# A change to a kernel

A Trainium2 kernel in Tile. Each change is traced through the code before it is run; then its result is given, and at the end why.

## The inputs

The reference program's inputs, by name, type and shape:

~~~text
x: float32 [12500, 16]
src: int32 [412500]
dst: int32 [412500]
edge_attr_8: float32 [412500, 8]
edge_weight: float32 [412500]
node_vec1: float32 [12500, 1]
L0_gnn_W_msg_tp: float32 [16, 8, 16]
L0_gnn_W_msg_lin: float32 [16, 16]
L0_gnn_W_upd_tp: float32 [16, 16, 16]
L0_gnn_W_upd_lin: float32 [16, 16]
L1_gnn_weight_matrix: float32 [8, 16, 16]
L1_gnn_bias: float32 [16]
L2_gnn_node_enc_w0: float32 [16, 64]
L2_gnn_node_enc_b0: float32 [64]
L2_gnn_node_enc_w1: float32 [64, 64]
L2_gnn_node_enc_b1: float32 [64]
L2_gnn_node_enc_g: float32 [64]
L2_gnn_node_enc_beta: float32 [64]
L2_gnn_edge_enc_w0: float32 [8, 64]
L2_gnn_edge_enc_b0: float32 [64]
L2_gnn_edge_enc_w1: float32 [64, 64]
L2_gnn_edge_enc_b1: float32 [64]
L2_gnn_edge_enc_g: float32 [64]
L2_gnn_edge_enc_beta: float32 [64]
L2_gnn_edge_blk_w0: float32 [2, 192, 64]
L2_gnn_edge_blk_b0: float32 [2, 64]
L2_gnn_edge_blk_w1: float32 [2, 64, 64]
L2_gnn_edge_blk_b1: float32 [2, 64]
L2_gnn_edge_blk_g: float32 [2, 64]
L2_gnn_edge_blk_beta: float32 [2, 64]
L2_gnn_node_blk_w0: float32 [2, 128, 64]
L2_gnn_node_blk_b0: float32 [2, 64]
L2_gnn_node_blk_w1: float32 [2, 64, 64]
L2_gnn_node_blk_b1: float32 [2, 64]
L2_gnn_node_blk_g: float32 [2, 64]
L2_gnn_node_blk_beta: float32 [2, 64]
L2_gnn_dec_w0: float32 [64, 64]
L2_gnn_dec_b0: float32 [64]
L2_gnn_dec_w1: float32 [64, 16]
L2_gnn_dec_b1: float32 [16]
L3_gnn_W1: float32 [32, 16]
L3_gnn_b1: float32 [32]
L3_gnn_W2: float32 [16, 32]
L3_gnn_b2: float32 [16]
~~~

## The kernel

This version passes the check below. Parts that the changes do not touch are left out, as marked.

~~~python
import math
from contextlib import ExitStack, contextmanager
import concourse.bass as bass
import concourse.tile as tile
from concourse import bass_isa, mybir
from concourse.bass import ds
from concourse.bass_types import dram_disjoint_views
from concourse.masks import make_identity
from concourse._compat import with_exitstack
F32 = mybir.dt.float32
BF16 = mybir.dt.bfloat16
I32 = mybir.dt.int32
# ... lines 13 to 16 left out
P = 128
# ... lines 18 to 32 left out
PG = 7
SG = 49
PARTS = [(0, 16), (16, 16), (32, TO)]
LAG = 5
# ... lines 37 to 40 left out
def tile_gnn(ctx: ExitStack, tc: tile.TileContext, a: dict, out: bass.AP):
    nc = tc.nc
    v, sc, pe, gp, sp = nc.vector, nc.scalar, nc.tensor, nc.gpsimd, nc.sync
# ... lines 44 to 50 left out
    consts = ctx.enter_context(tc.tile_pool(name="consts", bufs=1))
# ... lines 52 to 54 left out
    def banks(**bufs):
        with tc.tile_pool(name="psum", bufs=1, space=bass.MemoryType.PSUM) as pool:
# ... lines 57 to 60 left out
    def bank(tag):
        pool, bufs = now[0]
        return pool.tile([P, 512], F32, name=tag, bufs=bufs[tag])
    ident = consts.tile([P, P], F32, name="ident")
    make_identity(nc, ident)
    iota_row = consts.tile([P, P], F32, name="iota_row")
    gp.iota(iota_row, pattern=[[1, P]], base=0, channel_multiplier=0,
            allow_small_or_imprecise_dtypes=True)
    spare_row = consts.tile([P, 1], F32, name="spare_row")
    gp.iota(spare_row, pattern=[[0, 1]], base=NP, channel_multiplier=1,
            allow_small_or_imprecise_dtypes=True)
    earlier = consts.tile([P, P], F32, name="earlier")
# ... lines 73 to 75 left out
    iota_bf = consts.tile([P, P], BF16, name="iota_bf")
    v.tensor_copy(iota_bf, iota_row)
    iota_col = consts.tile([P, 1], F32, name="iota_col")
    gp.iota(iota_col, pattern=[[0, 1]], base=0, channel_multiplier=1, allow_small_or_imprecise_dtypes=True)
    minus_col = consts.tile([P, 1], F32, name="minus_col")
    v.tensor_scalar(minus_col, iota_col, -1.0, None, op0=ALU.mult)
    one_col = consts.tile([P, 1], F32, name="one_col")
    v.memset(one_col, 1.0)
    ones_r = consts.tile([P, P], BF16, name="ones_r")
    v.memset(ones_r, 0.0)
    v.memset(ones_r[0:3, :], 1.0)
    sel16 = consts.tile([P, 16], F32, name="sel16")
# ... lines 88 to 90 left out
    ones3 = consts.tile([3, P], BF16, name="ones3")
# ... lines 92 to 94 left out
    def load_w(name, src, rows, cols):
        t = consts.tile([rows, cols], F32, name=name)
        sp.dma_start(t, src)
        return t
    def load_b(name, src, n):
        t = consts.tile([P, n], F32, name=name)
        sp.dma_start(t, row_bc(src, n))
        return t
    def center(t, n):
        m = consts.tile([t.shape[0], 1], F32, name="row_mean", bufs=2)
# ... lines 105 to 107 left out
    def pair_diag(name, src, centered):
        d = consts.tile([P, P], F32, name=name)
        two = consts.tile([P, 64], F32, name=name + "_2")
# ... lines 111 to 118 left out
    def bias_rows(name, src, centered):
        b = consts.tile([3, 64], F32, name=name + "_f")
# ... lines 121 to 123 left out
        part = consts.tile([3, 3, 64], BF16, name=name + "_p")
        back = consts.tile([3, 64], F32, name=name + "_b")
        acc = consts.tile([3, 64], F32, name=name + "_a")
        for k in range(3):
            v.tensor_copy(part[:, k, :], b)
            v.tensor_copy(back, part[:, k, :])
            v.tensor_sub(b, b, back)
            if k == 0:
                v.tensor_scalar(acc, back, ident[0:3, 0:1], None, op0=ALU.mult)
            else:
                v.scalar_tensor_tensor(acc, back, ident[0:3, k:k + 1], acc, op0=ALU.mult, op1=ALU.add)
        r = consts.tile([P, 8, 64], BF16, name=name)
        v.memset(r, 0.0)
        v.tensor_copy(r[0:3], acc[:, None, :].to_broadcast([3, 8, 64]))
        return r.rearrange("p t f -> p (t f)")
    def rsqrt(y, s, n, pool, scale, eps):
        t = pool.tile([P, n], F32, name="rs_t")
        v.tensor_scalar(s, s, scale, eps, op0=ALU.mult, op1=ALU.add)
        v.tensor_single_scalar(t.bitcast(I32), s.bitcast(I32), 1, op=ALU.arith_shift_right)
        v.tensor_scalar(y.bitcast(I32), t.bitcast(I32), -1.0, float(RSQRT_SEED), op0=ALU.mult, op1=ALU.add)
        v.tensor_scalar(s, s, -0.5, None, op0=ALU.mult)
        for _ in range(3):
            v.tensor_mul(t, y, y)
            v.tensor_mul(t, t, s)
            v.scalar_tensor_tensor(y, t, 1.5, y, op0=ALU.add, op1=ALU.mult)
    def bc_last(t, n):
        return t[:, :, None].to_broadcast([t.shape[0], t.shape[1], n])
    def bc_mid(t, m):
        return t[:, None, :].to_broadcast([t.shape[0], m, t.shape[1]])
    wmsg = load_w("wmsg", a["L0_gnn_W_msg_tp"].rearrange("i j h -> i (j h)"), 16, 128)
    v.tensor_scalar(wmsg, wmsg, 1.0 / math.sqrt(16 * 8), None, op0=ALU.mult)
    wmsg_hj = consts.tile([16, 128], F32, name="wmsg_hj")
    v.tensor_copy(wmsg_hj.rearrange("i (h j) -> i h j", h=16), wmsg.rearrange("i (j h) -> i h j", j=8))
    wml = load_w("wml", a["L0_gnn_W_msg_lin"], 16, 16)
    v.tensor_scalar(wml, wml, 0.25, None, op0=ALU.mult)
    wupd = load_w("wupd", a["L0_gnn_W_upd_tp"].rearrange("i h k -> i (h k)"), 16, 256)
    v.tensor_scalar(wupd, wupd, 1.0 / 16.0, None, op0=ALU.mult)
    wul = load_w("wul", a["L0_gnn_W_upd_lin"], 16, 16)
    v.tensor_scalar(wul, wul, 0.25, None, op0=ALU.mult)
    w1t = load_w("w1t", a["L1_w_iao"], 16, 128)
    w1c = consts.tile([P, 16], F32, name="w1c")
    for j in range(8):
        sp.dma_start(w1c[16 * j:16 * j + 16, :], a["L1_w_iao"][:, 16 * j:16 * j + 16])
    b1_l1 = load_b("b1_l1", a["L1_gnn_bias"], 16)
    p2 = "L2_gnn_"
    ne_w0 = load_w("ne_w0", a[p2 + "node_enc_w0"], 16, 64)
    ne_b0 = load_b("ne_b0", a[p2 + "node_enc_b0"], 64)
    ne_w1 = load_w("ne_w1", a[p2 + "node_enc_w1"], 64, 64)
    center(ne_w1, 64)
    ne_b1 = load_b("ne_b1", a[p2 + "node_enc_b1"], 64)
    center(ne_b1, 64)
    ne_g = load_b("ne_g", a[p2 + "node_enc_g"], 64)
    ne_be = load_b("ne_be", a[p2 + "node_enc_beta"], 64)
    ee_w0 = consts.tile([P, 8, 64], F32, name="ee_w0")
    v.memset(ee_w0, 0.0)
    for t in range(TS):
        sp.dma_start(ee_w0[8 * t:8 * t + 8, t % 8, :], a[p2 + "edge_enc_w0"])
    ee_w0 = ee_w0.rearrange("p t f -> p (t f)")
    ec_w0 = consts.tile([P, 8, 64], F32, name="ec_w0")
    v.memset(ec_w0, 0.0)
    for t in range(8):
        sp.dma_start(ec_w0[WORDS * t:WORDS * t + 8, t, :], a[p2 + "edge_enc_w0"])
        sp.dma_start(ec_w0[WORDS * t + W_ONE:WORDS * t + W_ONE + 1, t, :], row_bc(a[p2 + "edge_enc_b0"], 64, 1))
    ec_w0 = ec_w0.rearrange("p t f -> p (t f)")
    ee_b0 = bias_rows("ee_b0", a[p2 + "edge_enc_b0"], False)
    ee_w1 = pair_diag("ee_w1", a[p2 + "edge_enc_w1"], True)
    ee_b1 = bias_rows("ee_b1", a[p2 + "edge_enc_b1"], True)
    ee_g = load_b("ee_g", a[p2 + "edge_enc_g"], 64)
    ee_be = load_b("ee_be", a[p2 + "edge_enc_beta"], 64)
    def twice(name, src):
        t = consts.tile([P, 1], F32, name=name)
        for k in range(2):
            sp.dma_start(t[64 * k:64 * k + 64, :], bass.AP(tensor=src.tensor, offset=src.offset, ap=[[1, 64], [1, 1]]))
        return t
    ee_g2 = twice("ee_g2", a[p2 + "edge_enc_g"])
    ee_be2 = twice("ee_be2", a[p2 + "edge_enc_beta"])
    eb, nb = [], []
    for s in range(2):
        w0, f = a[p2 + "edge_blk_w0"][s], {}
        f["w0e"] = pair_diag(f"eb_w0e{s}", w0[0:64, :], False)
        f["w0sd"] = consts.tile([64, 128], F32, name=f"eb_w0sd{s}")
        sp.dma_start(f["w0sd"][:, 0:64], w0[64:128, :])
# ... lines 206 to 211 stand in the diff
        f["g2"] = twice(f"eb_g2{s}", a[p2 + "edge_blk_g"][s])
        eb.append(f)
        f = {}
        f["w0"] = load_w(f"nb_w0{s}", a[p2 + "node_blk_w0"][s], 128, 64)
        f["b0"] = load_b(f"nb_b0{s}", a[p2 + "node_blk_b0"][s], 64)
        f["w1"] = load_w(f"nb_w1{s}", a[p2 + "node_blk_w1"][s], 64, 64)
        center(f["w1"], 64)
        f["b1"] = load_b(f"nb_b1{s}", a[p2 + "node_blk_b1"][s], 64)
        center(f["b1"], 64)
        f["g"] = load_b(f"nb_g{s}", a[p2 + "node_blk_g"][s], 64)
        f["be"] = load_b(f"nb_be{s}", a[p2 + "node_blk_beta"][s], 64)
        nb.append(f)
    eb[0]["sum_be"], eb[1]["sum_be"] = consts.tile([P, 64], F32, name="sum_be"), eb[1]["be"]
    v.tensor_add(eb[0]["sum_be"], eb[0]["be"], ee_be)
    be0 = twice("eb_be2", a[p2 + "edge_blk_beta"][0])
    be_w0e = consts.tile([P, 64], F32, name="be_w0e")
    with banks(**usual):
        pb0 = bank("pa")
        pe.matmul(pb0[:, 0:64], lhsT=be0[0:64, :].to_broadcast([64, P]), rhs=eb[1]["w0e"][0:64, 0:64], start=True,
                  stop=True)
        v.tensor_copy(be_w0e, pb0[:, 0:64])
    dec_w0 = load_w("dec_w0", a[p2 + "dec_w0"], 64, 64)
    dec_b0 = load_b("dec_b0", a[p2 + "dec_b0"], 64)
    dec_w1 = load_w("dec_w1", a[p2 + "dec_w1"], 64, 16)
    dec_b1 = load_b("dec_b1", a[p2 + "dec_b1"], 16)
    gw1 = load_w("gw1", a["L3_w1_t"], 16, 32)
    gb1 = load_b("gb1", a["L3_gnn_b1"], 32)
    gw2 = load_w("gw2", a["L3_w2_t"], 32, 16)
    gb2 = load_b("gb2", a["L3_gnn_b2"], 16)
    t_msg = dram.tile([NP, 128], F32, name="t_msg")
    t_l1 = dram.tile([NP, 128], F32, name="t_l1")
    t_src = [dram.tile([NP, 64], F32, name=f"t_src{s}") for s in range(2)]
    t_dst = [dram.tile([NP, 64], F32, name=f"t_dst{s}") for s in range(2)]
    t_gc = [dram.tile([NP, 16], F32, name=f"t_gc{s}") for s in range(2)]
    g_l0 = [dram.tile([NP + P, 16], F32, name=f"g_l0{r}") for r in range(REP)]
    g_l1 = dram.tile([NP + P, 17], F32, name="g_l1")
    g_l2 = [dram.tile([NP + P, 64], F32, name=f"g_l2{s}") for s in range(2)]
    g_gc = [dram.tile([NP + P, 16], F32, name=f"g_gc{s}") for s in range(2)]
    e_keep = dram.tile([NB, P, TS * 64], F32, name="e_keep")
    cells = nc.dram_tensor("cells", [ND * RM + SG * TL * P, WORDS], F32).ap()
    t_h = dram.tile([NP, 16], F32, name="t_h")
    g_e = dram.tile([NP, 64], F32, name="g_e")
    e_feat = [dram.tile([ND // 2, P, TT * P], F32, name=f"e_feat{s}") for s in range(2)]
    t_node = dram.tile([NP, 64], F32, name="t_node")
    slot_lo = nc.dram_tensor("slot_lo", [ND, 2 * TT * P], U8).ap()
    t_acc = dram.tile([NP, 16], F32, name="t_acc")
    m_over = dram.tile([ND, P, TO * 16], F32, name="m_over")
    def rows(t):
        return t[0:NP, :].rearrange("(p c) d -> p c d", c=C)
    X = keep.tile([P, C, 16], F32, name="X")
    H = keep.tile([P, C, 16], F32, name="H")
    DIS = keep.tile([P, C], F32, name="DIS")
    sp.dma_start(X, a["x"].rearrange("(p c) d -> p c d", c=C))
    with tc.tile_pool(name="prep", bufs=1) as wk:
        zero = wk.tile([P, (C + 1) * 64], F32, name="zero")
        v.memset(zero, 0.0)
        for t in [*g_l0, g_l1, *g_l2, *g_gc, t_acc]:
            sp.dma_start(t.rearrange("(p c) d -> p (c d)", p=P), zero[:, :t.shape[0] // P * t.shape[1]])
    cells_i = keep.tile([1, 1], I32, name="cells_i")
    est_i = keep.tile([1, P], I32, name="est_i")
    tall = keep.tile([P, 2], F32, name="tall")
    deg = keep.tile([P, ND], F32, name="deg")
    cur = keep.tile([P, 1], F32, name="cur")
    def window_starts(wk):
        n = NB * TS
        di = wk.tile([P, n], I32, name="ws_di")
        sp.dma_start(di, a["dst"].rearrange("(p j) -> p j", p=P))
        v.tensor_single_scalar(di, di, 7, op=ALU.arith_shift_right)
        df = wk.tile([P, n], F32, name="ws_df")
        v.tensor_copy(df, di)
        est = wk.tile([P, P], F32, name="ws_est")
        part = wk.tile([P, P], F32, name="ws_part")
        hit = wk.tile([P, n], F32, name="ws_hit")
        at = wk.tile([P, 4], F32, name="ws_at")
        num = wk.tile([P, 4], F32, name="ws_num")
        v.memset(est, 0.0)
        for j in range(4):
            v.tensor_scalar(at[:, j:j + 1], df[:, 0:1], float(j), None, op0=ALU.add)
            v.tensor_scalar(hit, df, at[:, j:j + 1], None, op0=ALU.is_equal)
            v.tensor_reduce(num[:, j:j + 1], hit, AX.X, ALU.add)
# ... lines 292 to 300 left out
    def sort_edges():
        with tc.tile_pool(name="ws", bufs=1) as wk:
            window_starts(wk)
        with tc.tile_pool(name="so1", bufs=1) as one, tc.tile_pool(name="so", bufs=2) as ed, \
# ... lines 305 to 317 left out
            k["before"] = one.tile([P, TL, TL], F32, name="before")
# ... lines 319 to 328 left out
            acc = [bank("acc") for _ in range(4)]
            for b in acc:
                pe.matmul(b, lhsT=nought[:, 0:P], rhs=nought, start=True, stop=True, skip_group_check=True)
# ... lines 332 to 336 left out
            k["ps"] = bank("po")
            k["pc"] = bank("pc")
            v.tensor_copy(k["pc"][:, 0:P], iota_row)
            et = mybir.EngineType
            with tc.For_i(0, ND, SG) as i, tc.manual_schedule(engines={et.PE, et.DVE, et.Activation, et.SP}):
                ws = [Window(i, g, k, ed) for g in range(SG)]
                ws[0].load()
                for g in range(SG + LAG):
# ... lines 345 to 356 left out
                    old, new = at(LAG), at(0)
# ... lines 358 to 364 left out
                    for w in new:
# ... lines 366 to 372 left out
                    for w in new:
# ... lines 374 to 379 left out
                    for w in new:
# ... lines 381 to 408 left out
    class Window:
# ... lines 410 to 443 left out
        def count(self):
            ps = self.k["ps"]
            for o, w in (0, self.k["tri"]), (2 * P, self.k["ones_bf"]):
                for t in range(0, TL, 2):
                    n = min(2, TL - t)
                    pe.matmul(ps[:, o:o + n * P], lhsT=w, rhs=self.ohs[:, t:t + n, :].rearrange("p t s -> p (t s)"),
                              start=o + t == 0, stop=o > 0 and t == TL - 1, skip_group_check=True)
# ... lines 451 to 471 left out
            v.tensor_tensor(eq, eq, self.k["before"], ALU.mult)
# ... lines 473 to 518 left out
        def slot_rows(self):
            pt = bank("pl")
# ... lines 521 to 536 left out
        def gather(self, *chunks):
            for i in chunks:
                t0, k = CHUNKS[i]
                self.got[i] = pl = bank("pl")
                for t in range(k):
                    o = (t0 + t) % 16 * P
                    pe.matmul(pl[:, t * P:(t + 1) * P], lhsT=self.hots[t0 // 16][:, o:o + P], rhs=self.win, start=True,
                              stop=True, skip_group_check=True)
# ... lines 545 to 556 left out
        def message(self, i):
# ... lines 558 to 560 left out
            if t0 < TC:
                for q in range(4):
                    r = slice(CAP * q, CAP * (q + 1))
# ... lines 564 to 568 left out
        def to_sources(self, acc):
            for t in range(TC):
                o = t % 8 * 64
                pe.matmul(acc[t // 8][0:C, o:o + 64], lhsT=self.hot[:, t, :],
                          rhs=self.k["parted"][self.g % 2][:, t, :, :].rearrange("p q f -> p (q f)"),
                          start=False, stop=True, skip_group_check=True)
    def node_linear(src, win, w, wout, wk, take):
        k0 = min(4, 512 // wout)
        for c in range(0, C, k0):
            k = min(k0, C - c)
            pt = bank("pt")
# ... lines 580 to 583 left out
            po = bank("po")
# ... lines 585 to 588 left out
    def biased(dst, b, then=None):
        def take(c, k, ps):
            v.tensor_tensor(dst[:, c:c + k, :], ps, bc_mid(b, k), ALU.add)
            if then is not None:
                sc.activation(dst[:, c:c + k, :], dst[:, c:c + k, :], then)
# ... lines 594 to 617 left out
    class Adding:
        def __init__(self, tables, idx, vals, n, w, ed, first=0):
            self.tables, self.idx, self.vals, self.n, self.w, self.ed, self.first = tables, idx, vals, n, w, ed, first
        def compare(self):
# ... lines 622 to 624 left out
            same = self.same = ed.tile([P, n, P], F32, name="same")
            for t0 in range(0, n, 4):
                k = min(4, n - t0)
                pt = bank("pt")
# ... lines 629 to 643 left out
        def sums(self):
# ... lines 645 to 647 left out
            for t0 in range(0, n, m):
                k = min(m, n - t0)
                po = bank("po")
# ... lines 651 to 670 left out
    def run_blocks(body):
        with tc.tile_pool(name="ed", bufs=2) as ed:
            with tc.For_i(0, NB, 1) as i:
                body(Block(i, ed))
    class Block:
        def __init__(self, at, ed):
            self.at, self.ed = at, ed
        def tile(self, name, shape, dtype=F32, bufs=None):
            return self.ed.tile([P, *shape], dtype, name=name, bufs=bufs)
# ... lines 680 to 699 left out
        def pairs_to_features(self, name, x):
            xt = self.tile(name, [8, P], bufs=1)
            for hf in range(2):
                pt = bank("pt")
# ... lines 704 to 709 left out
        def linear(self, xt, w, bias):
            banks = []
            for hf in range(2):
                po = bank("po")
                pe.matmul(po, lhsT=ones3, rhs=bias[0:3, :], start=True, stop=False, skip_group_check=True)
                for j in range(4):
                    pe.matmul(po[:, j * P:(j + 1) * P], lhsT=xt[:, 4 * hf + j, :], rhs=w,
                              start=False, stop=j == 3, skip_group_check=True)
                banks.append(po)
            return banks
        def norm(self, banks, g):
# ... lines 721 to 727 left out
            for hf in range(2):
                o = slice(8 * hf, 8 * hf + 8)
# ... lines 730 to 752 left out
    def l2_block(s):
        def body(b):
# ... lines 755 to 758 left out
            if s == 0:
                ea = b.load("ea", ea_v, [TS * 8])
                pt = bank("pt")
# ... lines 762 to 765 left out
                for hf in range(2):
                    k = slice(64 * hf, 64 * hf + 64)
                    po = bank("po")
                    pe.matmul(po, lhsT=ones3, rhs=ee_b0[0:3, :], start=True, stop=False, skip_group_check=True)
                    pe.matmul(po, lhsT=eat[k, :], rhs=ee_w0[k, :], start=False, stop=True, skip_group_check=True)
# ... lines 771 to 778 left out
            for hf in range(2):
                o = slice(8 * hf, 8 * hf + 8)
                po = bank("po")
                for j in range(4):
                    pe.matmul(po[:, j * P:(j + 1) * P], lhsT=et[:, 4 * hf + j, :], rhs=f["w0e"], start=j == 0,
                              stop=j == 3, skip_group_check=True)
# ... lines 785 to 787 left out
            y = b.norm(b.linear(b.pairs_to_features("ht", hid), f["w1"], f["b1"]), f["g"])
            v.tensor_tensor(y, y, bc_mid(f["be"], TS), ALU.add)
# ... lines 790 to 809 left out
    def l1_table():
        with tc.tile_pool(name="n1t", bufs=1) as wk:
# ... lines 812 to 831 left out
    class Summed:
# ... lines 833 to 855 left out
        def gather(self, i):
            if i == 0:
                self.x = bank("po")
            t0, k = GROUPS[i]
            for t in range(k if t0 < TC else 0):
                for q in range(4):
                    o = t * P + CAP * q
                    pe.matmul(self.x[CAP * q:CAP * (q + 1), (t0 + t) * 16:(t0 + t + 1) * 16], lhsT=self.hs[i][:, o:o + CAP],
                              rhs=self.tab[:, TC * q + t0 + t, :], start=True, stop=True, skip_group_check=True)
# ... lines 865 to 871 left out
    def over_windows(make):
        et = mybir.EngineType
        n = len(GROUPS)
        with tc.tile_pool(name="cw", bufs=2) as ed:
# ... lines 876 to 897 left out
    def l1_cells():
        class Messages(Summed):
# ... lines 900 to 907 left out
            def add(self, i):
                if i == 0:
                    self.acc = bank("po")
# ... lines 911 to 914 left out
            def end(self, k):
# ... lines 916 to 922 left out
                elif k == 2:
                    self.pt = bank("pt")
                    pe.transpose(self.pt[:, 0:P], self.got[:, 0:P], ident)
                elif k == 3:
                    self.turned = ed.tile([P, P], F32, name="gt1")
                    sc.copy(self.turned, self.pt[:, 0:P])
                elif k == 4:
                    pm = bank("pt")
# ... lines 931 to 933 left out
        with tc.tile_pool(name="l1t", bufs=1) as one:
# ... lines 935 to 938 left out
    class Pair:
        first_features = False
        new_features = False
        def __init__(self, m, ed):
            self.m, self.ed, self.ft, self.hot, self.ys = m, ed, {}, {}, {}
# ... lines 944 to 959 left out
        def blocks(self, c):
            return 4 if c < 9 else TO - 4
        def silu(self, po, c):
            n = self.blocks(c) * P
            self.hid = self.ed.tile([P, 4 * P], F32, name="hidn", bufs=3)
            sc.activation(self.hid[:, :n], po[:, :n], AF.Silu)
        def outs(self, c, w1, b1):
            k, po, hid = self.blocks(c), bank("po"), self.hid
            n = k * P
            pe.matmul(po[:, :n], lhsT=ones_r, rhs=b1[:, :n], start=True, stop=False, skip_group_check=True)
            for j in range(k):
                pe.matmul(po[:, j * P:(j + 1) * P], lhsT=hid[:, j * P:(j + 1) * P], rhs=w1, start=False,
                          stop=j == k - 1, skip_group_check=True)
            sq = self.ed.tile([P, 8, 64], F32, name="sq")
            sc.activation(flat(sq)[:, :n], po[:, :n], AF.Square)
            self.ys[c] = self.ed.tile([P, 4, P], F32, name="y", bufs=12)
            sc.copy(flat(self.ys[c])[:, :n], po[:, :n])
            return lambda: v.tensor_reduce(self.sums[:, 8 * c:8 * c + 2 * k], sq[:, :2 * k, :], AX.X, ALU.add)
        def normed(self):
            self.r = self.ed.tile([P, 2 * TT], F32, name="nr")
            rsqrt(self.r, self.sums, 2 * TT, self.ed, 1.0 / 64, EPS)
        def scale(self, c):
            k = self.blocks(c)
            w = flat(self.ys[c])[:, :k * P].rearrange("p (t f) -> p t f", f=64)
            v.tensor_tensor(w, w, bc_last(self.r[:, 8 * c:8 * c + 2 * k], 64), ALU.mult)
            hot = self.hot[c] = self.ed.tile([P, 2, 4, P], F32, name="hot2")
            for w in range(2):
                if c < 8:
                    lo = self.lod[:, w, 0:TC].rearrange("p (h t) -> p h t", h=2)[:, :, 2 * c:2 * c + 2]
                    v.tensor_tensor(hot[:, w].rearrange("p (h t) d -> p h t d", h=2),
                                    iota_row[:, None, None, :].to_broadcast([P, 2, 2, P]),
                                    lo[:, :, :, None].to_broadcast([P, 2, 2, P]), ALU.is_equal)
                else:
                    o = TC + 4 * (c - 8)
                    v.tensor_tensor(hot[:, w, :k, :], bc_mid(iota_row, k), bc_last(self.lod[:, w, o:o + k], P),
                                    ALU.is_equal)
        def turn(self, c):
            pt = bank("pt")
            for j in range(self.blocks(c)):
                pe.transpose(pt[:, j * P:(j + 1) * P], self.ys[c][:, j, :], ident)
            return pt
        def row(self, s, c):
            o = 4 * c * P
            return e_feat[s][ds(self.m, 1), :, o:o + self.blocks(c) * P].rearrange("o p f -> (o p) f")
        def to_targets(self, c):
            if c == 0:
                self.acc = bank("pa")
            y, hot = self.ys[c], self.hot[c]
            if c < 8:
                work = [(w, y[:, 2 * w + t, 64 * h:64 * h + 64], hot[:, w, 2 * h + t, :])
                        for t in range(2) for h in range(2) for w in range(2)]
            else:
                work = [(w, y[:, o, 64 * w:64 * w + 64], hot[:, w, o, :])
                        for o in range(self.blocks(c)) for w in range(2)]
            for i, (w, lhsT, rhs) in enumerate(work):
                pe.matmul(self.acc[64 * w:64 * w + 64, 0:P], lhsT=lhsT, rhs=rhs, start=c == 0 and i < 2,
                          stop=c == 9 and i >= len(work) - 2, skip_group_check=True)
        def total(self, g2):
            self.got = self.ed.tile([P, P], F32, name="got2")
            sc.activation(self.got, self.acc[:, 0:P], AF.Copy, scale=g2)
        def finish(self, be, before, after):
            ed = self.ed
            pt = bank("pt")
            pe.transpose(pt[:, 0:P], self.got, ident)
            add = ed.tile([P, 2, 64], F32, name="add2")
            sums = pt[:, 0:P].rearrange("p (d f) -> p d f", d=2)
            if before is None:
                v.tensor_copy(add, sums)
            else:
                v.tensor_tensor(add, sums, self.old, ALU.add)
            for w in range(2 if be is not None else 0):
                v.scalar_tensor_tensor(add[:, w, :], be, deg[:, ds(self.m * 2 + w, 1)], add[:, w, :], op0=ALU.mult,
                                       op1=ALU.add)
            sp.dma_start(after[ds(self.m * (2 * P), 2 * P), :].rearrange("(d p) f -> p d f", d=2), add)
        def load_sums(self, t):
            self.old = self.ed.tile([P, 2, 64], F32, name="old2", bufs=3)
            sp.dma_start(self.old, t[ds(self.m * (2 * P), 2 * P), :].rearrange("(d p) f -> p d f", d=2))
    def over_pairs(make):
        et = mybir.EngineType
        with tc.tile_pool(name="cp", bufs=2) as ed:
            with tc.For_i(0, ND // 2, PG) as i, tc.manual_schedule(engines={et.PE, et.DVE, et.Activation, et.SP}):
# ... lines 1041 to 1047 stand in the diff
                    new, old = (ws[g] if g < PG else None), (ws[g - 1] if g else None)
                    then = ws[g + 1] if g + 1 < PG else None
                    if new:
# ... lines 1051 to 1060 stand in the diff
                            then.load_more()
                        if new and c < 9:
                            new.hot_rows(c + 1)
                        if new and c < 10:
                            new.hidden(c)
                        if old:
                            if c == 0:
                                old.normed()
                            if c < 10:
                                old.scale(c)
                            if c:
                                old.features(c - 1)
                        if new and c:
                            reduce = new.output(c - 1)
                        if new and c < 10:
                            new.activate(c)
                        if old and c:
                            old.to_targets(c - 1)
                        if new and c:
                            reduce()
                        if ended and c == 1:
                            ended.end()
                            ended = None
                        if old:
                            old.also(c)
                        if old and c == 10:
                            old.total(old.gain)
                            ended = old
                ended.end()
    class Encoded(Pair):
        gain = ee_g2
        def load_more(self):
            self.over = self.ed.tile([P, 2, TO, 16], F32, name="over")
            sp.dma_start(self.over.rearrange("p d t f -> p d (t f)"),
                         m_over[ds(self.m * 2, 2), :, :].rearrange("d p f -> p d f"))
        def load_features(self, c):
            pass
        def start(self):
            Pair.start(self)
            self.idx = self.ed.tile([P, 2, TO], I32, name="idx")
            v.tensor_copy(self.idx, self.c[:, :, TC:, W_SRC].bitcast(I32))
            self.eat = {0: self.words(0)}
        def words(self, part):
            pt, n = bank("pt"), 8 * WORDS if part < 2 else TO * WORDS
            k = 2 if part < 2 else 1
            for h in range(k):
                t0 = 16 * h + 8 * part if part < 2 else TC
                for w in range(2):
                    o = (2 * h + w) * P
                    pe.transpose(pt[:n, o:o + P], flat(self.c[:, w, t0:t0 + n // WORDS, :]), ident)
            eat = self.ed.tile([P, 4, P], F32, name="eatt", bufs=3)
            sc.copy(eat[:n, :2 * k, :].rearrange("p k s -> p (k s)"), pt[:n, :2 * k * P])
            return eat
        def hot_rows(self, c):
            if c == 2:
                self.eat[1] = self.words(1)
            if c == 6:
                self.eat[2] = self.words(2)
        def hidden(self, c):
            self.po = po = bank("po")
            if c < 8:
                by = po.rearrange("p (w t s) -> p w t s", w=2, t=2)
                for t in range(2):
                    o = (2 * c + t) % 8 * 64
                    for h in range(2):
                        pe.matmul(by[64 * h:64 * h + 64, :, t, :], lhsT=ec_w0[:, o:o + 64],
                                  rhs=self.eat[c // 4][:, 2 * h:2 * h + 2, :], start=True, stop=True, skip_group_check=True)
            else:
                n = TO * WORDS
                for j in range(self.blocks(c)):
                    o = 4 * (c - 8) + j
                    for w in range(2):
                        pe.matmul(po[64 * w:64 * w + 64, j * P:(j + 1) * P], lhsT=ec_w0[:n, o * 64:(o + 1) * 64],
                                  rhs=self.eat[2][:n, w, :], start=True, stop=True, skip_group_check=True)
        def activate(self, c):
            self.silu(self.po, c)
        def output(self, c):
            return self.outs(c, ee_w1, ee_b1)
        def features(self, c):
            n = self.blocks(c) * P
            ft = self.ed.tile([P, 4 * P], F32, name="ft", bufs=3)
            sc.activation(ft[:, :n], self.turn(c)[:, :n], AF.Identity, bias=ee_be2, scale=ee_g2)
            sp.dma_start(self.row(0, c), ft[:, :n])
        def also(self, c):
            w, at = (0, c - 1) if c < 5 else (1, c - 5)
            idx, vals = self.idx[:, w, :], self.over[:, w]
            if at == 0:
                self.adding = Adding(g_l0, idx, vals, TO, 16, self.ed, TO * w)
                self.adding.compare()
            elif at == 1:
                self.adding.rows()
            elif at == 2:
                self.adding.sums()
                self.adding.add()
        def end(self):
            self.finish(None, None, g_e)
    def encode_cells():
        over_pairs(Encoded)
    def l2_cells(s):
        f = eb[s]
        class Updated(Pair):
            gain = f["g2"]
            tab = None
            def load_more(self):
                ed = self.ed
                self.us = self.places(0, 0, TC, "us2", 1)
                self.ud = self.places(1, 0, TC, "ud2", 1)
                self.uo = self.places(1, TC, TT, "uo2", 2)
                self.td = td = ed.tile([P, 2, 64], F32, name="td")
                sp.dma_start(td, t_dst[s][ds(self.m * (2 * P), 2 * P), :].rearrange("(d p) f -> p d f", d=2))
                self.load_sums(g_e if s == 0 else g_l2[0])
                self.xo = ed.tile([P, 2, TO, 64], F32, name="xo2", bufs=2)
                for w in range(2):
                    for t in range(TO):
                        gp.indirect_dma_start(out=self.xo[:, w, t, :], out_offset=None, in_=t_src[s],
                                              in_offset=bass.IndirectOffsetOnAxis(
# ... lines 1177 to 1183 stand in the diff
                if s == 1:
                    v.tensor_tensor(self.td, self.td, bc_mid(be_w0e, 2), ALU.add)
                self.hd, self.hs = {}, {}
            def hot_rows(self, c):
                ed = self.ed
                hd = self.hd[c] = ed.tile([P, 2, 2, 2 * P], F32, name="hot_dt")
                if c < 8:
                    def of(u):
                        return u.rearrange("n w (h x) -> n w h x", h=2)[:, :, :, 2 * c * P:2 * (c + 1) * P]
                    hs = self.hs[c] = ed.tile([C, 2, 2, 2 * P], F32, name="hot_st")
                    v.tensor_scalar(hd, of(self.ud), iota_col, None, op0=ALU.is_equal)
                    v.tensor_scalar(hs, of(self.us), iota_col[:C, :], None, op0=ALU.is_equal)
                else:
                    o, n = (c - 8) * 4 * P, self.blocks(c) * P
                    v.tensor_scalar(hd.rearrange("p w h x -> p w (h x)")[:, :, :n], self.uo[:, :, o:o + n], iota_col, None,
# ... lines 1199 to 1210 stand in the diff
                    for w in range(2):
                        for h in range(2):
                            half(h, po[:, 2 * w * P:2 * (w + 1) * P], self.td[:, w, :], hd[:, w, h, :])
                    for t in range(2):
                        for q in range(4):
                            o = t * P + CAP * q
                            for h in range(2):
                                half(h, by[:, :, t, CAP * q:CAP * (q + 1)], self.tab[:, TC * q + 16 * h + 2 * c + t, :],
                                     hs[:, :, h, o:o + CAP], stop=True)
                else:
                    hd = hd.rearrange("p w h x -> p w (h x)")
                    for w in range(2):
                        half(w, po[:, :n], self.td[:, w, :], hd[:, w, :n])
                    for j in range(self.blocks(c)):
                        for w in range(2):
                            half(w, po[:, j * P:(j + 1) * P], self.xo[:, w, 4 * (c - 8) + j, :], ident, stop=True)
# ... lines 1227 to 1233 stand in the diff
                    ft = self.ft[c]
                    v.scalar_tensor_tensor(ft[:, :n], self.turn(c)[:, :n], f["g2"], ft[:, :n], op0=ALU.mult, op1=ALU.add)
                    sp.dma_start(self.row(1, c), ft[:, :n])
            def also(self, c):
                pass
            def end(self):
                self.finish(f["sum_be"], True, g_l2[s])
        def stage():
            with tc.tile_pool(name="l2t", bufs=1) as one:
                Updated.tab = table(one, t_src[s], 64)
                over_pairs(Updated)
        return stage
    def l3_cells(s):
        class Weighted(Summed):
            source = t_gc[s]
            by_dve = (0,)
            def values(self, i):
                t0, k = GROUPS[i]
                x = self.vals[i] = self.ed.tile([P, 9, 16], F32, name="xw", bufs=3)
                v.tensor_tensor(x[:, :k, :], self.rows(i), bc_last(self.c[:, t0:t0 + k, W_EW], 16), ALU.mult)
                v.memset(x[:, k:k + 1, :], 0.0)
            def add(self, i):
                if i == 0:
                    self.acc = bank("po")
                t0, k = GROUPS[i]
                x = self.vals[i].rearrange("p t f -> p (t f)")
                for t in range(k):
                    q = 32 * (t % 4)
                    pe.matmul(self.acc[q:q + 32, 0:P], lhsT=x[:, 16 * t:16 * t + 32], rhs=self.hd[i][:, t, :],
                              start=t0 + t < 4, stop=t0 + t >= TT - 4, skip_group_check=True)
            def end(self, k):
                if k == 1:
                    self.four = self.ed.tile([P, P], F32, name="four")
                    sc.copy(self.four, self.acc[:, 0:P])
                elif k == 2:
                    self.pb = bank("pt")
                    pe.matmul(self.pb[:, 0:16], lhsT=self.four, rhs=sel16, start=True, stop=True)
                elif k == 3:
                    sums = self.ed.tile([P, 16], F32, name="add3")
                    sc.copy(sums, self.pb[:, 0:16])
                    sp.dma_start(g_gc[s][ds(self.d * P, P), :], sums)
        def stage():
            with tc.tile_pool(name="l3t", bufs=1) as one:
                Weighted.tab = table(one, t_gc[s], 16)
                over_windows(Weighted)
        return stage
    with tc.tile_pool(name="n0", bufs=1) as wk:
        relu_ln(H, X, wk)
        with banks(**usual):
            table128(wmsg_hj, t_msg, wk)
    sort_edges()
    whole = ctx.enter_context(banks(**usual))
    def l0_table():
        with tc.tile_pool(name="n0t", bufs=1) as wk:
            table128(wmsg, t_msg, wk)
    on_cells(encode_cells, l0_block, l0_table)
    with tc.tile_pool(name="n1", bufs=1) as wk:
        acc = wk.tile([P, C, 16], F32, name="acc")
        sp.dma_start(acc, rows(g_l0[0]))
        for r in range(1, REP):
            more = wk.tile([P, C, 16], F32, name="more", bufs=2)
            sp.dma_start(more, rows(g_l0[r]))
            v.tensor_add(acc, acc, more)
        more = wk.tile([P, C, 16], F32, name="more", bufs=2)
        sp.dma_start(more, rows(t_acc))
        v.tensor_add(acc, acc, more)
        agg = wk.tile([P, C, 16], F32, name="agg")
        node_linear(acc, 16, wml, 16, wk, plain(agg))
        u = wk.tile([P, C, 16], F32, name="u")
        def bilinear(c, k, ps):
            prod = wk.tile([P, 2, 16, 16], F32, name="uprod", bufs=2)
            for j in range(k):
                v.tensor_tensor(prod[:, j], ps[:, j, :].rearrange("p (h o) -> p h o", h=16),
                                bc_last(agg[:, c + j, :], 16), ALU.mult)
            v.tensor_reduce(u[:, c:c + k, :], prod[:, :k].rearrange("p c h o -> p c o h"), AX.X, ALU.add)
        node_linear(H, 16, wupd, 256, wk, bilinear)
        sc.activation(u, u, AF.Silu)
        u2 = wk.tile([P, C, 16], F32, name="u2")
        node_linear(u, 16, wul, 16, wk, plain(u2))
        v.tensor_add(X, X, H)
# ... lines 1314 to 1326 left out
    with tc.tile_pool(name="n2", bufs=1) as wk:
# ... lines 1328 to 1335 left out
        some = wk.tile([P, C], F32, name="some")
        v.tensor_scalar(some, wdeg, 0.0, None, op0=ALU.is_gt)
# ... lines 1338 to 1349 left out
    def node_update(s, wk):
        f = nb[s]
        hid = wk.tile([P, C, 64], F32, name="hid")
        with tc.tile_pool(name="nu", bufs=1) as one:
# ... lines 1354 to 1358 left out
        node_linear(hid, 64, f["w1"], 64, wk, biased(y, f["b1"]))
# ... lines 1360 to 1364 left out
    with tc.tile_pool(name="n3", bufs=1) as wk:
# ... lines 1366 to 1369 left out
    with tc.tile_pool(name="n4", bufs=1) as wk:
# ... lines 1371 to 1386 left out
    with tc.tile_pool(name="n5", bufs=1) as wk:
# ... lines 1388 to 1395 left out
    with tc.tile_pool(name="n6", bufs=1) as wk:
# ... lines 1397 to 1447 left out
~~~

## The check

Each version is built for the chip and then run in the instruction-level simulator with its race detector on. The run must end, and the outputs must be finite and agree with the reference within bounds. A version can fail by a data race, a semaphore race, a deadlock, NaN or inf, wrong values, a read of memory that it has not written, or a refusal by the build. The simulator fills memory that was never written with NaN and refuses most reads of bytes that still belong to an earlier tile. Tile gives a tile its slot at its first write; tiles of one tag take their slots in the order in which the code first writes them, while other ready work may be reordered; a deadlock over slots is found when the kernel is built.

## Change 1, to the kernel above

~~~diff
--- before.py
+++ after.py
@@ -206,6 +206,10 @@
         sp.dma_start(f["w0sd"][:, 64:128], w0[128:192, :])
         f["b0"] = load_b(f"eb_b0{s}", a[p2 + "edge_blk_b0"][s], 64)
         f["w1"] = pair_diag(f"eb_w1{s}", a[p2 + "edge_blk_w1"][s], True)
+        f["w1x"] = consts.tile([P, P], F32, name=f"eb_w1x{s}")
+        v.memset(f["w1x"], 0.0)
+        sp.dma_start(f["w1x"][0:64, 64:128], f["w1"][64:128, 64:128])
+        sp.dma_start(f["w1x"][64:128, 0:64], f["w1"][0:64, 0:64])
         f["b1"] = bias_rows(f"eb_b1{s}", a[p2 + "edge_blk_b1"][s], True)
         f["g"] = load_b(f"eb_g{s}", a[p2 + "edge_blk_g"][s], 64)
         f["be"] = load_b(f"eb_be{s}", a[p2 + "edge_blk_beta"][s], 64)
@@ -1041,7 +1045,7 @@
                 ws = [make(i + g, ed) for g in range(PG)]
                 ws[0].load()
                 ws[0].load_more()
-                for c in range(3):
+                for c in range(4):
                     ws[0].load_features(c)
                 ended = None
                 for g in range(PG + 1):
@@ -1051,10 +1055,10 @@
                         new.start()
                         new.hot_rows(0)
                     for c in range(11):
-                        if new and c < 7:
-                            new.load_features(c + 3)
-                        elif then and c >= 8:
-                            then.load_features(c - 8)
+                        if new and c < 6:
+                            new.load_features(c + 4)
+                        elif then and 6 < c:
+                            then.load_features(c - 7)
                         if then and c == 5:
                             then.load()
                         if then and c == 7:
@@ -1177,7 +1181,7 @@
                                                   ap=self.c[:, w, TC + t, W_SRC:W_SRC + 1].bitcast(I32), axis=0))
             def load_features(self, c):
                 n = self.blocks(c) * P
-                self.ft[c] = ft = self.ed.tile([P, 4 * P], F32, name="ft", bufs=15 if s == 0 else 6)
+                self.ft[c] = ft = self.ed.tile([P, 4 * P], F32, name="ft", bufs=17 if s == 0 else 7)
                 sp.dma_start(ft[:, :n], self.row(s, c))
             def start(self):
                 Pair.start(self)
@@ -1199,12 +1203,19 @@
                                     op0=ALU.is_equal)
             def hidden(self, c):
                 n = self.blocks(c) * P
-                self.po = po = bank("po")
+                if c % 2 == 0:
+                    self.pos = [bank("po") for _ in range(2)]
+                    for half in range(2):
+                        for e in range(2):
+                            h, m = (half + e) % 2, self.blocks(c + e) * P
+                            x = slice(64 * h, 64 * h + 64)
+                            pe.matmul(self.pos[e][64 * half:64 * half + 64, :m], lhsT=f["w0e"][x, x],
+                                      rhs=self.ft[c + e][x, :m], start=True, stop=False, skip_group_check=True)
+                self.po = po = self.pos[c % 2]
                 hd = self.hd[c]
                 def half(h, out, lhsT, rhs, start=False, stop=False):
-                    pe.matmul(out[64 * h:64 * h + 64], lhsT=lhsT, rhs=rhs, start=start, stop=stop, skip_group_check=True)
-                for h in range(2):
-                    half(h, po[:, :n], f["w0e"][:, 64 * h:64 * h + 64], self.ft[c][:, :n], start=True)
+                    o = 64 * ((h + c) % 2)
+                    pe.matmul(out[o:o + 64], lhsT=lhsT, rhs=rhs, start=start, stop=stop, skip_group_check=True)
                 if c < 8:
                     hs = self.hs[c]
                     by = po.rearrange("p (w t s) -> p w t s", w=2, t=2)
@@ -1227,7 +1238,7 @@
             def activate(self, c):
                 self.silu(self.po, c)
             def output(self, c):
-                return self.outs(c, f["w1"], f["b1"])
+                return self.outs(c, f["w1x"] if c % 2 else f["w1"], f["b1"])
             def features(self, c):
                 if s == 0:
                     n = self.blocks(c) * P
~~~

### Trace

1. Hunks in order.
 - Setup: new `eb_w1x{s}`, [128,128] F32 in `consts`. It is memset, then two SBUF-to-SBUF DMAs from `f["w1"]` fill its off-diagonal blocks.
 - `over_pairs` prologue: four feature chunks are loaded instead of three.
 - `over_pairs` body: the prefetch becomes `c + 4` for `c < 6`, and `c - 7` of the next pair for `6 < c`.
 - Tag `ft`: bufs 15 to 17 (s=0) and 6 to 7 (s=1).
 - `hidden`: even `c` takes two `po` banks and runs four 64x64 matmuls for chunks c and c+1. The row halves of odd chunks are swapped.
 - `output`: odd chunks use `w1x`.

2. Who writes `w1x` before its first read? `v.memset(f["w1x"], 0.0)` covers all 128x128, then the DMAs write [0:64,64:128] and [64:128,0:64]. The source `f["w1"]` comes from `pair_diag(..., True)` on the line before; part of that body is left out. Tile tracks the memset-to-DMA overlap and the DMA-to-PE read. Each DMA has F32 on both sides and takes its partitions from dim 0. No NaN byte remains in `w1x`.

3. Prefetch indices. The prologue loads 0..3. With `new`, c=0 loads 4 and c=5 loads 9; c=6 loads nothing; c=7..10 load 0..3 of `then`. Each chunk 0..9 is loaded exactly once per pair. At g=PG-1 `then` is None, and at g=PG both are None. `load_features` uses only `self.m`, `self.ft` and `self.ed`, with `self.ft` made in `__init__`; calling it at c=7, before `then.load_more()`, needs nothing from that call. For `Encoded` the method is `pass`, so that stage is unaffected.

4. Is `ft[c+1]` present when `hidden(c)` reads it? At c=0, chunks 0..4 are loaded. At c=8 it reads 8 and 9, and 9 was loaded at c=5.

5. `ft` slots, s=0. Number the tiles 10g+k. At step c of pair g the tile 10g+c+4 is first written, before `old.features(c - 1)`. The old pair has then finished chunks up to c-2, tile 10(g-1)+c-2. The distance is 16, so 16 slots suffice and there are 17. A middle trip, g=1 c=3: tile 17 takes the slot of tile 0, which `features(0)` stored at c=1. For `then` at c=7..10: tile 10(g+1)+c-7 against finished tile 10(g-1)+c-2 gives 15. The passing order needs 15 by the same count and has 15. No cycle here.

6. `ft` slots, s=1. The printed part of `features` uses `ft` only under `if s == 0`, so the last reader is `hidden`. At even c the load of c+4 comes before `hidden(c)`, with chunks up to c-1 read: distance 5. At odd c the chunks up to c are read: distance 4. Seven slots hold that.

7. Space: s=0 adds 2 tiles of 512*4 = 2048 B, so 4096 B per partition; s=1 adds 2048 B; `w1x` adds 1024 B in total. The full sum cannot be formed, since many tiles lie in left-out lines.

8. `po` slots. Per step the code runs `hidden(c)`, `output(c-1)`, `activate(c)`. Sequence: c=0: po0, po1. c=1: `output(0)` is po2. c=2: po3, po4, then `output(1)` is po5. c=3: `output(2)` is po6. c=4: po7, po8.
 With two bufs, po5 would wait for po3, whose reader `activate(2)` comes after po5's own ScalarE reads: a cycle. With three, each of po5 to po8 finds a slot whose reader comes earlier: po5 one read at c=1, po6 one read at c=2, and po7 and po8 ones read by c=3. At c=8 and c=9 the same pattern holds, and the next pair's c=0 finds earlier readers issued. Three banks suffice. The `usual` dictionary is left out, so the number is not printed.

9. Values, even chunk. e=0: half 0 has h=0, x=0:64, output rows 0:64; half 1 has h=1, x=64:128, rows 64:128. The old form contracted all 128 rows with a block-diagonal `w0e`, whose off-blocks are zero, so the products agree.
 Odd chunk. e=1: half 0 has h=1, giving rows 0:64; half 1 has h=0, giving rows 64:128. Later matmuls use `o = 64 * ((h + c) % 2)`: c=1, h=1 gives 0 and h=0 gives 64. The sides agree. For c>=8 the same helper takes `w` as h.

10. Output of odd chunks: hidden rows 0:64 hold half 1. `w1x[0:64, 64:128]` is the second diagonal block, so half 1 lands in columns 64:128; rows 64:128 (half 0) land in columns 0:64 through the first block. The `b1` row addition is untouched, and `y` comes out in normal order. `output(c - 1)` passes the chunk's own number, so the parity matches.

11. Widths: `m = self.blocks(c + e) * P`. c=8 gives m=512, and e=1 gives (TO-4)*128. The `n` used later for c=9 is equal, and `silu` reads only `:n`. No unwritten PSUM column is read.

12. Names: `for half in range(2)` binds `half` as an integer, then `def half` rebinds it before any call. Every call of `half(...)` comes after the def. On odd c the loop is skipped and `self.pos` stays from c-1.

13. Accumulation: each `start=True` clears its bank in two quadrants only, 0-1 or 2-3. The two starts in one bank touch different quadrants, so neither clears the other's bits. pos[1] waits one step with its partial sum, while PE writes the other banks that `bank` hands out. `stop=True` stays on the last matmuls, and the Trainium skill on PSUM says the flag has no effect on hardware.

14. Row tiles. Order: (rows 0, cols 0, bank A), (rows 64, cols 0, B), (rows 64, cols 64, A), (rows 0, cols 64, B). Matmuls 1 and 3 come from different row tiles into one bank and may overlap. The Trainium skill on PSUM quotes AWS that different row tiles cannot access one bank at once; its measured collision between row tiles is in one bank x quadrant. Here A takes quadrants 0-1 from row tile 0 and quadrants 2-3 from row tile 64, so the quadrants are disjoint. Matmuls 1 and 2 share quadrants but use different banks. So a check by bank x quadrant stays quiet, while one by whole bank would report it. This does not close fully.

15. Next writers of the same quadrants: `half(h, ..., self.td[:, w, :], ...)` contracts all 128 partitions. It uses both row tiles, so it cannot run in the array beside an unfinished 64-row matmul; MATMULs also complete in program order by the tensor engine page of the Trainium skill. The `tab` matmuls follow on C rows starting at partition 0. If C is at most 64 they share row tile 0 with one another.

16. Operand legality: `w0e[x, x]` and `ft[x, :m]` both start at partition 0 or 64, outputs start at 0 or 64, and each output is at most 512 F32 columns.

17. Weighing: values, `ft` slots and initialisation hold by the printed lines. Remaining risks, in order: a bank conflict between row tiles (step 14), the unseen `po` count (step 8), and the space total (step 7). The riskiest new access is the row-64 matmul into bank A while row tile 0 writes it; `self.pos[e][64 * half:64 * half + 64, :m]` keeps the two in separate quadrants. The forecast is that the version passes.

Verdict before the run: it passes the check (chance of passing: 68 in 100).

### Result

The version passed the check. It also gave the right result on a Trainium2 chip.

## Why change 1 passed

A near version deadlocked:

~~~text
DeadlockException: Deadlock detected!
Tile ft_29725 (needed by I-29726, InstDMACopy from kernel.py::1185) is waiting for a slot of tag 'ft' (without tag= or offset=, a tile's tag is its name) of pool 'cp' (bufs=15); all of that tag's slots are held by ft_29224, ft_29226, ft_29228, ft_29230, ft_29239, ft_29273, ft_29312, ft_29357, ft_29396, ft_29441, ft_29525, ft_29603, ft_29636, ft_29655, ft_29672.
If the tiles on a line above must be live at the same time, raise bufs= for their tag or give some of them another tag.
  line 1455, in kernel: with tile.TileContext(nc) as tc:
~~~

From that version to this one:

~~~diff
--- before.py
+++ after.py
@@ -1182,5 +1182,5 @@
             def load_features(self, c):
                 n = self.blocks(c) * P
-                self.ft[c] = ft = self.ed.tile([P, 4 * P], F32, name="ft", bufs=15 if s == 0 else 6)
+                self.ft[c] = ft = self.ed.tile([P, 4 * P], F32, name="ft", bufs=17 if s == 0 else 7)
                 sp.dma_start(ft[:, :n], self.row(s, c))
             def start(self):
~~~

The easiest break was the `ft` slot count in the s == 0 stage. Number the tiles 10 per pair. With `new.load_features(c + 4)`, step c of pair g first writes tile 10g+c+4, before `old.features(c - 1)` in the same step. Tiles through 10(g-1)+c-2 are finished by then, so 16 tiles are live. `bufs=17 if s == 0` holds them with one to spare. In the s == 1 stage 5 are live by the same count, and it has 7 slots.

The near version had 15. The message lists 15 holders, ft_29224 to ft_29672. That fits the four prologue tiles, chunks 4 to 9 of the first pair, chunks 0 to 3 of the second, and its chunk 4. The waiting ft_29725 is then likely chunk 5 of the second pair, loaded at c == 1. By the code it needs the first pair's chunk 0, whose last use, the store in `features(0)`, comes later in that step on the same `sp` queue. `manual_schedule` lists SP among its engines. The message names the holders, not that store, so this pair is likely.

The deciding rule comes from code and message: where the live tiles' last uses come later on the same queue as a first write, in the order that `manual_schedule` fixes, a tag needs as many slots as tiles live at that first write. The old lookahead needed 15 and had 15. A run with 16 slots: not run.

The trace in hindsight. Step 5 decided it: it counted 16 live tiles, against 17 slots, and 15 for the old order. That recounts correctly and explains the near version's failure.



Left-out lines carried steps 2 and 9 (the body of `pair_diag`), step 7 (the space total), step 8 (the number of `po` banks) and step 15 (the value of C). The pass settles the first four for this build and run. The row-tile doubt of step 14 got the right result on a Trainium2 chip; the quadrant separation it named matches the measured collisions, while the AWS sentence on whole banks in the Trainium skill's PSUM page is stricter.

To carry over. When a prefetch is lengthened by one chunk, recount the tiles live at each first write, including those whose last use comes later in the same step on the same queue, and compare with `bufs` for each stage.
